# A change to a kernel

A Trainium2 kernel in raw Bass. Each change is traced through the code before it is run; then its result is given, and at the end why.

## The inputs

From the reference program:

~~~python
kernel_name = 'mk_hybrid_d1_jaxref_r8_7beba3'
~~~

The reference program's inputs, by name, type and shape:

~~~text
L0_attn_a_x: float32 [1, 2048, 128]
L0_attn_a_w_qkv: float32 [128, 3072]
L0_attn_a_w_gates: float32 [128, 16]
L0_attn_a_w_out: float32 [1024, 128]
L0_attn_b_wq_w: float32 [128, 128]
L0_attn_b_wq_b: float32 [128]
L0_attn_b_wk_w: float32 [128, 128]
L0_attn_b_wk_b: float32 [128]
L0_attn_b_wv_w: float32 [128, 128]
L0_attn_b_wv_b: float32 [128]
L0_attn_b_wo_w: float32 [128, 128]
L0_attn_b_wo_b: float32 [128]
L0_ffn_Wg_s: float32 [256, 128]
L0_ffn_Wu_s: float32 [256, 128]
L0_ffn_Wd_s: float32 [128, 256]
L0_ffn_Wg: float32 [8, 256, 128]
L0_ffn_Wu: float32 [8, 256, 128]
L0_ffn_Wd: float32 [8, 128, 256]
L0_ffn_Wr: float32 [8, 128]
L0_ffn_rb: float32 [8]
~~~

## The kernel

This version passes the check below. Parts that the changes do not touch are left out, as marked.

~~~python
from contextlib import ExitStack
import concourse.bass as bass
from concourse import mybir
F32 = mybir.dt.float32
F32R = mybir.dt.float32r
ACT = mybir.ActivationFunctionType
ALU = mybir.AluOpType
AX = mybir.AxisListType
P = 128
T = 2048
BLK = 512
NB = T // BLK
NT = T // P
# ... lines 14 to 18 left out
KT_PER_BLK = BLK // P
def spread(full, diagonal):
    n, out = len(full) + len(diagonal), []
    ends = [-(-(i + 1) * n // len(diagonal)) - 1 for i in range(len(diagonal))]
    full, diagonal = iter(full), iter(diagonal)
    for i in range(n):
        out.append(next(diagonal) if i in ends else next(full))
    return out
def steps_of_a_pair():
# ... lines 28 to 30 left out
    for qb in range(1, NB - 1):
        steps += spread(full(qb), diagonal(qb))
    a, b = diagonal(NB - 1), diagonal(0)
    return steps + spread(full(NB - 1), [a[0], b[0], a[1], a[2], b[1], a[3]]) + b[2:]
# ... lines 35 to 43 left out
def blk(b, n=BLK):
    return slice(b * n, (b + 1) * n)
class Semaphores:
    def __init__(self, nc, ctx):
        self.nc, self.ctx, self.of = nc, ctx, {}
    def __call__(self, part, name):
        if (part, name) not in self.of:
            self.of[part, name] = self.ctx.enter_context(self.nc.semaphore(f"{part}_{name}"))
# ... lines 52 to 59 left out
def layer_norm(nc, sems, part, x, xn, x_hi, x_lo, name, x_loaded=None, beside=None, router=None):
    Q = P // NB
    R, HALF = 2, BLK // 2
    S = 2
    with ExitStack() as ctx:
        sb = lambda n, s, d=F32: ctx.enter_context(nc.sbuf_tensor(f"{name}_{n}", s, d))
        sem = lambda n: sems(part, n)
# ... lines 67 to 72 left out
        centred = sb("centred", [P, T])
        squared = sb("squared", [P, T])
# ... lines 75 to 77 left out
        mean = ctx.enter_context(nc.psum_tensor(f"{name}_mean", [P, NB, BLK], F32))
        var = ctx.enter_context(nc.psum_tensor(f"{name}_var", [P, HALF], F32))
        spread = ctx.enter_context(nc.psum_tensor(f"{name}_spread", [P, S, BLK], F32))
        mean_at_ready, table_loaded, pick_r_ready = sem("mean_at_ready"), sem("table_loaded"), sem("pick_r_ready")
        const_ready, zero_ready, pick_ready, mean_ready, centred_ready = sem("const_ready"), sem("zero_ready"), sem("pick_ready"), sem("mean_ready"), sem("centred_ready")
        squared_ready, var_ready, std_ready = sem("squared_ready"), sem("var_ready"), sem("std_ready")
        rstd_ready, rstd_hi_ready, rstd_split, spread_ready = sem("rstd_ready"), sem("rstd_hi_ready"), sem("rstd_split"), sem("spread_ready")
        xn_ready, hi_ready = sem("xn_ready"), sem("hi_ready")
        if router:
            weights, probs = router
            logits = sb("logits", [P, NT, ROUTED])
            logits_ps = ctx.enter_context(nc.psum_tensor(f"{name}_logits_ps", [P, NT, ROUTED], F32))
            logits_computed, logits_ready = sem("logits_computed"), sem("logits_ready")
# ... lines 91 to 96 left out
        def _(pool):
            nc.gpsimd.memset(mean_of[:], 1.0 / P).then_inc(const_ready, 1)
            nc.gpsimd.memset(eps[:], EPS).then_inc(const_ready, 1)
# ... lines 100 to 104 left out
            nc.gpsimd.affine_select(out=pick[:], in_=pick[:], pattern=[[-Q, NB], [-1, R], [0, P]], compare_op=ALU.is_equal, fill=0.0,
                                    base=0, channel_multiplier=1).then_inc(pick_ready, 1)
# ... lines 107 to 111 left out
        def _(pe):
            pe.wait_ge(const_ready, 2)
# ... lines 114 to 119 left out
            for r in range(R):
                for b in range(NB):
                    nc.tensor.matmul(var[b * Q:(b + 1) * Q], mean_at[:, r], squared[:, blk(R * b + r, HALF)],
                                     start=(r == 0), stop=(r == R - 1), skip_group_check=True).then_inc(var_ready, 1)
            pe.wait_ge(pick_r_ready, 1)
            pe.wait_ge(rstd_split, 1)
            for b in range(NB):
                if b >= S:
                    pe.wait_ge(xn_ready, b - S + 1)
                for r in range(R):
                    out = spread[:, b % S, blk(r, HALF)]
                    nc.tensor.matmul(out, pick_r[:, b, r], rstd_hi[:], start=True, stop=False)
                    mm = nc.tensor.matmul(out, pick_r[:, b, r], rstd_lo[:], start=False, stop=True)
                mm.then_inc(spread_ready, 1)
            if router:
                pe.wait_ge(weights.router_loaded, 32)
                for t in range(NT):
                    pe.wait_ge(xn_ready, t * P // BLK + 1)
                    mm = nc.tensor.matmul(logits_ps[:, t], xn[:, blk(t, P)], weights.router[:], start=True, stop=True)
                mm.then_inc(logits_computed, 1)
        @block.scalar
        def _(act):
            act.wait_ge(const_ready, 2)
# ... lines 143 to 147 left out
            nc.scalar.copy(pick_r[:], pick[:]).then_inc(pick_r_ready, 1)
# ... lines 149 to 151 left out
            if x_hi is not None:
                for b in range(NB):
                    act.wait_ge(xn_ready, b + 1)
                    nc.scalar.copy(x_hi[:, blk(b)], xn[:, blk(b)]).then_inc(hi_ready, 1)
# ... lines 156 to 159 left out
        def _(dve):
            def rest(b):
                dve.wait_ge(hi_ready, b + 1)
                nc.vector.tensor_tensor(x_lo[:, blk(b)], xn[:, blk(b)], x_hi[:, blk(b)].bitcast(F32), ALU.subtract)
# ... lines 164 to 174 left out
            for b in range(NB):
                dve.wait_ge(spread_ready, b + 1)
                nc.vector.tensor_tensor(xn[:, blk(b)], centred[:, blk(b)], spread[:, b % S], ALU.mult).then_inc(xn_ready, 1)
# ... lines 178 to 181 left out
            if router:
                dve.wait_ge(logits_computed, 1)
                nc.vector.tensor_tensor(logits[:], logits_ps[:], weights.bias[:].unsqueeze(1).broadcast_to([P, NT, ROUTED]), ALU.add).then_inc(logits_ready, 1)
class AttentionWeights:
    def __init__(self, ctx, nc, sems, w_qkv):
        sb = lambda n, s, d=F32: ctx.enter_context(nc.sbuf_tensor(f"aw_{n}", s, d))
# ... lines 188 to 192 left out
        sb = lambda n, d=F32: ctx.enter_context(self.nc.sbuf_tensor(f"aw_{n}", [P, H * DH], d))
# ... lines 194 to 209 left out
def values_and_gates(nc, sems, xn, x_hi, x_lo, w, w_gates, v_dram, gate_dram):
# ... lines 211 to 214 left out
    with ExitStack() as ctx:
        sb = lambda n, s, d=F32: ctx.enter_context(nc.sbuf_tensor(f"vg_{n}", s, d))
        sem = lambda n: sems("vg", n)
        wg = sb("wg", [P, H])
        v_tile = sb("v_tile", [P, RV, VD])
        gate = sb("gate", [H, T])
        v_ps = ctx.enter_context(nc.psum_tensor("vg_v_ps", [P, NPS, BLK], F32))
        g_ps = ctx.enter_context(nc.psum_tensor("vg_g_ps", [H, 2, BLK], F32))
        wg_loaded = sem("wg_loaded")
        v_computed, v_copied_act, v_copied_dve = sem("v_computed"), sem("v_copied_act"), sem("v_copied_dve")
        g_computed, g_ready, stored = sem("g_computed"), sem("g_ready"), sem("stored")
        v_stored = [sem(f"v_stored{i}") for i in range(RV)]
# ... lines 227 to 241 left out
        def _(pe):
# ... lines 243 to 252 left out
            for b in range(NB):
                if b >= 2:
                    pe.wait_ge(g_ready, b - 1)
                nc.tensor.matmul(g_ps[:, b % 2], wg[:], xn[:, blk(b)], start=True, stop=True).then_inc(g_computed, 1)
        @block.scalar
        def _(act):
            for t in range(NT):
# ... lines 260 to 262 left out
                nc.scalar.copy(v_tile[:, t % RV, 0:HALF], v_ps[:, (2 * t) % NPS]).then_inc(v_copied_act, 1)
# ... lines 264 to 273 left out
def softcap_attention(nc, sems, x, x_hi, x_lo, weights, w_out, v_dram, gate_dram, den_dram, factor_dram):
# ... lines 275 to 279 left out
    with ExitStack() as ctx:
        sb = lambda n, s, d=F32: ctx.enter_context(nc.sbuf_tensor(f"at_{n}", s, d))
        psum = lambda n, s: ctx.enter_context(nc.psum_tensor(f"at_{n}", s, F32))
        sem = lambda n: sems("at", n)
        w_y = [sb(f"w_y{a}", [P, P]) for a in range(2)]
        q_hi = [[sb(f"q_hi{a}{h}", [P, T], F32R) for h in range(2)] for a in range(2)]
        q_lo = [[sb(f"q_lo{a}{h}", [P, T], F32R) for h in range(2)] for a in range(2)]
        k_hl = [[sb(f"k_hl{a}{h}", [P, T], F32R) for h in range(2)] for a in range(2)]
        v = [sb(f"v{a}", [P, NT, P]) for a in range(2)]
        capped = sb("capped", [P, 2, 2, BLK])
        probs = sb("probs", [P, RING, 2, BLK])
        psums = [sb(f"psums{a}", [P, 2, BLK]) for a in range(2)]
        ones = sb("ones", [P, DH])
        causal = sb("causal", [P, 2, P])
        den_row = sb("den_row", [P, 2, BLK])
        out_t = [sb(f"out_t{a}", [P, T]) for a in range(2)]
        factor_b = sb("factor_b", [P, T])
        den_r = sb("den_r", [P, 2 * T // P])
        gate_r = sb("gate_r", [P, 2 * T // P])
        rden = sb("rden", [P, 2 * T // P])
        factor = sb("factor", [P, 2 * T // P])
        scores = psum("scores", [P, 2, 2, BLK])
        o_ps = psum("o_ps", [P, 2, BLK])
        proj_ps = psum("proj_ps", [P, BLK])
        den_ps = psum("den_ps", [P, BLK])
        init_ready = sem("init_ready")
        proj_computed, proj_hi_ready, proj_ready = sem("proj_computed"), sem("proj_hi_ready"), sem("proj_ready")
        v_loaded, q_doubled = sem("v_loaded"), sem("q_doubled")
        scores_ready, tanh_done, exp_done, masked = sem("scores_ready"), sem("tanh_done"), sem("exp_done"), sem("masked")
        pv_done, summed, out_copied = sem("pv_done"), sem("summed"), sem("out_copied")
        den_computed, den_copied = sem("den_computed"), sem("den_copied")
        den_stored = [sem(f"den_stored{i}") for i in range(2)]
        den_loaded, rden_ready, factor_ready = sem("den_loaded"), sem("rden_ready"), sem("factor_ready")
        factor_stored, factor_loaded, normed, y_computed = sem("factor_stored"), sem("factor_loaded"), sem("normed"), sem("y_computed")
        w_y_loaded, y_added = sem("w_y_loaded"), sem("y_added")
        gate_loaded, gated, divided = sem("gate_loaded"), sem("gated"), sem("divided")
# ... lines 316 to 325 left out
        def rows_of(h):
            return slice(h * DH, (h + 1) * DH)
# ... lines 328 to 337 left out
        def queries(n):
            qb, j = STEPS[n]
            first = max(qb * BLK, j * P)
            return first, (qb + 1) * BLK - first, first - qb * BLK
        @block.sync
        def _(sp):
# ... lines 344 to 349 left out
            def factors(p, a, before):
                for stored in den_stored:
                    sp.wait_ge(stored, p * (16 * NB // 2))
                shape = dict(c=2 * T // P)
                sp.dma_start(den_r[:], den_dram[bass.ds(before, 1), 1:3].rearrange("a h (p c) -> (a h p) c", **shape)).then_inc(den_loaded, 16)
                sp.dma_start(gate_r[:], gate_dram[bass.ds(before, 1)].rearrange("a h (p c) -> (a h p) c", **shape)).then_inc(den_loaded, 16)
# ... lines 356 to 358 left out
                sp.dma_start(factor_dram.rearrange("h (p c) -> (h p) c", **shape), factor[:]).then_inc(factor_stored, 16)
                sp.wait_ge(factor_stored, p * 16)
                for h in range(2):
                    sp.dma_start(factor_b[h * DH:(h + 1) * DH, :], factor_dram[h:h + 1].broadcast_to([DH, T])).then_inc(factor_loaded, 16)
# ... lines 363 to 367 left out
            def pair(p, a, last):
# ... lines 369 to 378 left out
                if last:
                    sp.wait_ge(pv_done, p * NS)
                    for h in range(2):
                        sp.dma_start(gate_b[rows_of(h), :], gate_dram[p, h:h + 1].broadcast_to([DH, T])).then_inc(gate_loaded, 16)
# ... lines 383 to 397 left out
        def _(pe):
# ... lines 399 to 407 left out
            def outputs_of(p, g, a, n):
                qb, j = STEPS[n]
                _, width, at = queries(n)
                if DIAG[n]:
                    pe.wait_ge(masked, p * ND + sum(DIAG[:n]) + 1)
# ... lines 413 to 415 left out
                if j == 0:
                    wait(pe, out_copied, p * NB + PLACE[qb] - 1)
                for h in range(2):
                    last = nc.tensor.matmul(o_ps[h * DH:(h + 1) * DH, bank, at:BLK], v[a][:, j, h * DH:(h + 1) * DH],
                                            probs[:, n % RING, h, 0:width], start=(j == 0), stop=(n == LAST[qb]),
                                            skip_group_check=True)
# ... lines 422 to 434 left out
            def output_projection(p, a, b, last):
                if not last:
                    pe.wait_ge(proj_ready, (p + 1) * UNITS + sum(at <= n_of_y[b] for at in PROJ_AT))
# ... lines 438 to 443 left out
            def pair(p, a, last):
                for n in range(NS):
# ... lines 446 to 448 left out
                    elif not last:
# ... lines 450 to 454 left out
                    if n in PROJ_AT and not last:
# ... lines 456 to 458 left out
                        wait(pe, y_added, (p - 1) * NB + sum(at < n for at in Y_AT))
# ... lines 460 to 466 left out
                    elif not is_first(p):
# ... lines 468 to 483 left out
            for place, qb in enumerate(blocks_in_place()):
                pe.wait_ge(divided, place + 1)
                nc.tensor.matmul(scores[:, place // 2, place % 2], w_y[1][:], out_t[1][:, blk(qb)], start=True, stop=True).then_inc(y_computed, 1)
        @block.scalar
        def _(act):
# ... lines 489 to 507 left out
            for u in range(UNITS):
                act.wait_ge(proj_computed, u + 1)
                w, b = u // NB, u % NB
                for h in range(2):
                    leading = nc.scalar.copy((q_hi, k_hl)[w][0][h][rows_of(h), blk(b)], scores[rows_of(h), u // 2 % 2, u % 2])
# ... lines 513 to 519 left out
        def _(pool):
            def mask(p, g, n):
                pool.wait_ge(exp_done, g + 1)
                tile = probs[:, n % RING, :, 0:P]
                nc.gpsimd.tensor_tensor(tile, tile, causal[:], ALU.mult).then_inc(masked, 1)
            def normalise(p, a, b):
                if b == 0:
                    pool.wait_ge(factor_loaded, p * 32)
                    pool.wait_ge(out_copied, p * NB)
                part = factor_b[:, blk(b)]
                nc.gpsimd.tensor_tensor(part, out_t[1 - a][:, blk(b)], part, ALU.mult).then_inc(normed, 1)
# ... lines 531 to 540 left out
            nc.gpsimd.affine_select(out=causal[:], in_=causal[:], pattern=[[0, 2], [1, P]], compare_op=ALU.is_ge, fill=0.0,
                                    base=0, channel_multiplier=-1).then_inc(init_ready, 1)
# ... lines 543 to 545 left out
        def _(dve):
            def sum_probs(p, g, n):
                qb, j = STEPS[n]
                _, width, at = queries(n)
                if DIAG[n]:
                    dve.wait_ge(masked, p * ND + sum(DIAG[:n]) + 1)
                else:
                    dve.wait_ge(exp_done, g + 1)
                new, total = probs[:, n % RING, :, 0:width], psums[PLACE[qb] % 2][:, :, at:BLK]
# ... lines 555 to 576 left out
            def copy_outputs(p, a, qb):
# ... lines 578 to 580 left out
                nc.vector.tensor_copy(out_t[a][:, blk(qb)], o_ps[:, PLACE[qb] % 2]).then_inc(out_copied, 1)
# ... lines 582 to 589 left out
            def factors(p):
# ... lines 591 to 594 left out
                nc.vector.tensor_tensor(factor[:], rden[:], gate_r[:], ALU.mult).then_inc(factor_ready, 1)
# ... lines 596 to 610 left out
            def divide(qb):
                place, done = PLACE[qb], (PAIRS - 1) * NB + PLACE[qb] + 1
                rden, outputs = den_row[:, place % 2], out_t[1][:, blk(qb)]
# ... lines 614 to 618 left out
                nc.vector.tensor_tensor(rden, rden, gate_b[:, blk(qb)], ALU.mult).then_inc(gated, 1)
                dve.wait_ge(gated, place + 1)
                dve.wait_ge(out_copied, done)
                nc.vector.tensor_tensor(outputs, outputs, rden, ALU.mult).then_inc(divided, 1)
# ... lines 623 to 642 left out
CHUNKS = HID // P
UPB = EXPERTS * CHUNKS
RH = 6
# ... lines 646 to 648 left out
class MixtureWeights:
    def __init__(self, ctx, nc, sems):
        sb = lambda n, s, d=F32: ctx.enter_context(nc.sbuf_tensor(f"mw_{n}", s, d))
# ... lines 652 to 657 left out
        self.before = sb("before", [P, ROUTED, ROUTED])
# ... lines 659 to 664 left out
    def load(self, sp, wg_t, wu_t, wd_t, wr_t, rb):
        sp.dma_start(self.router[:], wr_t).then_inc(self.router_loaded, 16)
        sp.dma_start(self.bias[:], rb.unsqueeze(0).broadcast_to([P, ROUTED])).then_inc(self.router_loaded, 16)
# ... lines 668 to 671 left out
    def make_constants(self, pool):
# ... lines 673 to 675 left out
        self.nc.gpsimd.affine_select(out=self.before[:], in_=self.before[:], pattern=[[1, ROUTED], [-1, ROUTED]], compare_op=ALU.is_gt,
                                     fill=0.0, base=0, channel_multiplier=0).then_inc(self.before_ready, 1)
        self.nc.gpsimd.affine_select(out=self.ident[:], in_=self.ident[:], pattern=[[1, P]], compare_op=ALU.is_equal, fill=0.0,
                                     base=0, channel_multiplier=-1).then_inc(self.ident_ready, 1)
def experts(nc, sems, x, x_hi, x_lo, weights, probs, cw_dram, name, split):
    with ExitStack() as ctx:
        sb = lambda n, s, d=F32: ctx.enter_context(nc.sbuf_tensor(f"{name}_{n}", s, d))
        sem = lambda n: sems("ex", n)
# ... lines 684 to 689 left out
        silu = sb("silu", [P, RG, BLK])
        hid = sb("hid", [P, RG, BLK])
        hid_hi = sb("hid_hi", [P, RH, BLK], F32R)
        hid_lo = sb("hid_lo", [P, RH, BLK], F32R)
        weighted = sb("weighted", [P, RG, BLK])
        cw = sb("cw", [P, E, BLK])
        gate_ps = ctx.enter_context(nc.psum_tensor(f"{name}_gate_ps", [P, RG, BLK], F32))
        up_ps = ctx.enter_context(nc.psum_tensor(f"{name}_up_ps", [P, RG, BLK], F32))
        down_ps = ctx.enter_context(nc.psum_tensor(f"{name}_down_ps", [P, 1, BLK], F32))
        route_ps = ctx.enter_context(nc.psum_tensor(f"{name}_route_ps", [E * NT, P], F32))
        compared, step, cw_ready, cw_turned, cw_copied, stored = sem("compared"), sem("step"), sem("cw_ready"), sem("cw_turned"), sem("cw_copied"), sem("stored")
        w_hi_ready, w_split = sem("w_hi_ready"), sem("w_split")
        cw_loaded = [sem(f"cw_loaded{e}") for e in range(1, EXPERTS)]
        gate_ready, up_ready, silu_ready, hid_ready = sem("gate_ready"), sem("up_ready"), sem("silu_ready"), sem("hid_ready")
        hi_ready, lo_ready, down_ready, scaled, added = sem("hi_ready"), sem("lo_ready"), sem("down_ready"), sem("scaled"), sem("added")
# ... lines 705 to 711 left out
        def _(sp):
            def load(b, e):
                sp.dma_start(cw[:, e - 1], cw_dram[e - 1:e, bass.ds(b * BLK, BLK)].broadcast_to([P, BLK])).then_inc(cw_loaded[e - 1], 16)
# ... lines 715 to 724 left out
        def _(pe):
            def gate_up(b, i):
# ... lines 727 to 730 left out
                xs_hi, xs_lo = x_hi[:, bass.ds(b * BLK, BLK)], x_lo[:, bass.ds(b * BLK, BLK)]
# ... lines 732 to 737 left out
            def down(b, e):
                wait(pe, scaled, b * EXPERTS + e)
                for c in range(CHUNKS):
# ... lines 741 to 746 left out
                    mm = nc.tensor.matmul(down_ps[:, 0], hi, hid_lo[:, i % RH], start=False, stop=(c == CHUNKS - 1))
                mm.then_inc(down_ready, 1)
            def body(b, first, last):
                for i in range(UPB):
                    if i + LEAD < UPB:
                        gate_up(b, i + LEAD)
                    elif not last:
# ... lines 754 to 763 left out
        def _(act):
# ... lines 765 to 768 left out
            def lead_weights(e):
                act.wait_ge(weights.loaded[e], 48)
                nc.scalar.copy(weights.gu_hi[:, e], weights.gu[:, e]).then_inc(w_hi_ready, 1)
                nc.scalar.copy(weights.d_hi[:, e], weights.d[:, e]).then_inc(w_hi_ready, 1)
            def body(b, first, last):
                for i in range(UPB):
                    if i + 1 < UPB:
                        silu_of(b, i + 1)
                    elif not last:
# ... lines 778 to 780 left out
                    nc.scalar.copy(hid_hi[:, i % RH], hid[:, i % RG]).then_inc(hi_ready, 1)
# ... lines 782 to 789 left out
        def _(dve):
# ... lines 791 to 794 left out
            def hidden(b, i):
# ... lines 796 to 799 left out
                nc.vector.tensor_tensor(hid[:, i % RG], silu[:, i % RG], up_ps[:, i % RG], ALU.mult).then_inc(hid_ready, 1)
            def scale(b, e):
                wait(dve, down_ready, b * EXPERTS + e + 1)
                wait(dve, added, b * EXPERTS + e - RG + 1)
                if e == 0:
                    nc.vector.tensor_copy(weighted[:, e % RG], down_ps[:, 0]).then_inc(scaled, 1)
                else:
                    wait(dve, cw_loaded[e - 1], b * 16 + 16)
                    nc.vector.tensor_tensor(weighted[:, e % RG], cw[:, e - 1], down_ps[:, 0], ALU.mult).then_inc(scaled, 1)
            def body(b, first, last):
                for i in range(UPB):
                    if i + 1 < UPB:
                        hidden(b, i + 1)
                    elif not last:
                        hidden(b + 1, 0)
                    wait(dve, hi_ready, b * UPB + i + 1)
                    wait(dve, down_ready, b * EXPERTS + (i - RH) // CHUNKS + 1)
                    nc.vector.tensor_tensor(hid_lo[:, i % RH], hid[:, i % RG], hid_hi[:, i % RH].bitcast(F32), ALU.subtract).then_inc(lo_ready, 1)
                    if i % CHUNKS == 0 and i:
                        scale(b, i // CHUNKS - 1)
                    elif i == 0 and not first:
                        scale(b - 1, EXPERTS - 1)
                    if split and first and i % CHUNKS == 0 and i // CHUNKS + SPLIT_LEAD < EXPERTS:
                        rest_weights(i // CHUNKS + SPLIT_LEAD)
                if last:
                    scale(b, EXPERTS - 1)
            if split:
                for e in range(SPLIT_LEAD):
                    rest_weights(e)
            this = probs[:].unsqueeze(3).broadcast_to([P, NT, E, E])
            other = probs[:].unsqueeze(2).broadcast_to([P, NT, E, E])
            nc.vector.tensor_tensor(above[:], other, this, ALU.is_gt).then_inc(compared, 1)
            nc.vector.tensor_tensor(equal[:], other, this, ALU.is_equal).then_inc(compared, 1)
            dve.wait_ge(weights.before_ready, 1)
            dve.wait_ge(compared, 2)
            nc.vector.tensor_tensor(equal[:], equal[:], weights.before[:].unsqueeze(1).broadcast_to([P, NT, E, E]), ALU.mult).then_inc(step, 1)
            dve.wait_ge(step, 1)
            nc.vector.tensor_tensor(above[:], above[:], equal[:], ALU.add).then_inc(step, 1)
            dve.wait_ge(step, 2)
            nc.vector.tensor_reduce(rank[:], above[:], AX.X, ALU.add).then_inc(step, 1)
            dve.wait_ge(step, 3)
            nc.vector.scalar_tensor_tensor(out=cw_n[:].rearrange("p e t -> p t e"), in0=rank[:], scalar=float(TOP_K), in1=probs[:],
                                           op0=ALU.is_lt, op1=ALU.mult).then_inc(cw_ready, 1)
            dve.wait_ge(cw_turned, 1)
            nc.vector.tensor_copy(cw_t[:], route_ps[:]).then_inc(cw_copied, 1)
            hidden(0, 0)
            run_blocks(dve, body)
        @block.gpsimd
        def _(pool):
            for b in range(NB):
                for e in range(EXPERTS):
                    xs = x[:, blk(b)]
                    pool.wait_ge(scaled, b * EXPERTS + e + 1)
                    wait(pool, added, b * EXPERTS + e)
                    nc.gpsimd.tensor_tensor(xs, xs, weighted[:, e % RG], ALU.add).then_inc(added, 1)
HB = 16
DB = P // HB
PAD = 32
GROUPS = HB * PAD // P
PER_G = HB // GROUPS
STACK = 4
class LinearWeights:
    def __init__(self, ctx, nc, sems):
        sb = lambda n, s: ctx.enter_context(nc.sbuf_tensor(f"lw_{n}", s, F32))
        self.nat = sb("nat", [P, 3, P])
        self.bias_rep = sb("bias_rep", [P, 2, GROUPS])
        self.bq_c = sb("bq_c", [P, 1])
        self.bo_c = sb("bo_c", [P, 1])
        self.bkv_r = sb("bkv_r", [P, 2, P])
        self.loaded = sems("lw", "loaded")
    def load(self, sp, wq_t, wk_t, wv_t, bq, bq_groups, bk, bk_groups, bv, bo):
        for i, src in enumerate((wq_t, wk_t, wv_t)):
            sp.dma_start(self.nat[:, i], src).then_inc(self.loaded, 16)
        sp.dma_start(self.bq_c[:], bq.unsqueeze(1)).then_inc(self.loaded, 16)
        sp.dma_start(self.bo_c[:], bo.unsqueeze(1)).then_inc(self.loaded, 16)
        for i, src in enumerate((bq_groups, bk_groups)):
            for r in range(STACK):
                sp.dma_start(self.bias_rep[r * PAD:(r + 1) * PAD, i], src).then_inc(self.loaded, 16)
        for i, src in enumerate((bk, bv)):
            sp.dma_start(self.bkv_r[:, i], src.unsqueeze(0).broadcast_to([P, P])).then_inc(self.loaded, 16)
        sp.wait_ge(self.loaded, 16 * (7 + 2 * STACK))
def linear_attention(nc, sems, x, xn, w, wo_t):
    with ExitStack() as ctx:
        sb_in = lambda c, n, s, d=F32: c.enter_context(nc.sbuf_tensor(f"la_{n}", s, d))
# ... lines 884 to 899 stand in the diff
        units = [(b, kind, g) for b in range(NB) for kind, g in [("q_t", 0)] + [(kind, g) for g in range(GROUPS) for kind in "qk"]]
        NU = len(units)
        lo_steps = [sum({"q_t": 0, "q": 1, "k": 2}[kind] for _, kind, _ in units[:n + 1]) for n in range(NU)]
        KV_AFTER = {2 * t + 2: t for t in range(NT)}
        BANKS = 6
        with ExitStack() as c:
            w_rep = sb_in(c, "w_rep", [P, 2, GROUPS, STACK, PAD])
            qk_ps = psum(c, "qk_ps", [P, BANKS, BLK])
            kv_ps = psum(c, "kv_ps", [P, 2, BLK])
            block = c.enter_context(nc.Block())
            @block.gpsimd
            def _(pool):
                sems.clear(pool, "ln1", "ex")
                nc.gpsimd.memset(ones[:], 1.0).then_inc(const_ready, 1)
                pool.wait_ge(const_ready, 1)
                nc.gpsimd.affine_select(out=own_lo[:], in_=ones[:], pattern=[[-DB, HB]], compare_op=ALU.is_ge, fill=0.0,
                                        base=0, channel_multiplier=1).then_inc(own_lo_ready, 1)
# ... lines 917 to 929 stand in the diff
                    if t >= 2:
                        pe.wait_ge(kv_ready, t - 1)
                    nc.tensor.matmul(kv_ps[:, t % 2, 0:2 * P], xn[:, blk(t, P)], w.nat[:, 1:3].rearrange("p w d -> p (w d)"),
                                     start=True, stop=True).then_inc(kv_computed, 1)
                for n, (b, kind, g) in enumerate(units):
                    if n == 1:
                        pe.wait_ge(w_rep_ready, 2)
                    if n >= BANKS:
                        pe.wait_ge(qk_hi_ready, n - BANKS + 1)
                        pe.wait_ge(lo_ready, max(1, lo_steps[n - BANKS]))
                    weight = w.nat[:, 0] if kind == "q_t" else w_rep[:, "qk".index(kind), g].rearrange("p r d -> p (r d)")
                    nc.tensor.matmul(qk_ps[:, n % BANKS], weight, xn[:, blk(b)], start=True, stop=True).then_inc(qk_computed, 1)
                    if n in KV_AFTER:
                        keys_and_values(KV_AFTER[n])
            @block.scalar
            def _(act):
                for n, (b, kind, g) in enumerate(units):
                    act.wait_ge(qk_computed, n + 1)
                    if kind == "q_t":
                        out, bias = q_t[:, blk(b)], w.bq_c[:, 0:1]
                    else:
                        out, bias = (q_st if kind == "q" else k_st)[:, g, blk(b)], w.bias_rep[:, "qk".index(kind), g:g + 1]
                    nc.scalar.activation(out, qk_ps[:, n % BANKS], ACT.Identity, bias=bias).then_inc(qk_hi_ready, 1)
            @block.vector
            def _(dve):
                for i in range(2):
                    nc.vector.tensor_copy(w_rep[:, i], w.nat[:, i].rearrange("p (g d) -> p g d", g=GROUPS).unsqueeze(2)
                                          .broadcast_to([P, GROUPS, STACK, PAD])).then_inc(w_rep_ready, 1)
                dve.wait_ge(own_ready, 1)
                nc.vector.tensor_reduce(own_st[:], own[:].rearrange("p (r j) -> p j r", j=PER_G), AX.X, ALU.add).then_inc(own_st_ready, 1)
                def add_bias(t):
                    dve.wait_ge(kv_computed, t + 1)
                    nc.vector.tensor_tensor(kv_n[:, t], w.bkv_r[:], kv_ps[:, t % 2, 0:2 * P].rearrange("p (w d) -> p w d", w=2), ALU.add).then_inc(kv_ready, 1)
                for n, (b, kind, g) in enumerate(units):
                    if n in KV_AFTER:
                        add_bias(KV_AFTER[n])
                    if kind == "q_t":
                        continue
                    dve.wait_ge(qk_hi_ready, n + 1)
                    rows = [slice(2 * PAD, P)] if kind == "q" else [slice(PAD, 2 * PAD), slice(3 * PAD, P)]
                    for r in rows:
                        part = (q_st if kind == "q" else k_st)[r, g, blk(b)]
                        nc.vector.scalar_tensor_tensor(out=part, in0=qk_ps[r, n % BANKS], scalar=w.bias_rep[r, "qk".index(kind), g:g + 1],
                                                       in1=part.bitcast(F32), op0=ALU.add, op1=ALU.subtract).then_inc(lo_ready, 1)
# ... lines 974 to 995 stand in the diff
                                         start=True, stop=True).then_inc(scores_ready, 1)
                def outputs_of(t):
                    if t >= 2:
# ... lines 999 to 1023 stand in the diff
                            pe.wait_ge(state_ready, t)
                        nc.tensor.matmul(sums[:].rearrange("p h d -> p (h d)"), kv_n[:, t, 0], kv_n[:, t, 1], start=(t == 0),
                                         stop=True, skip_group_check=True).then_inc(sums_ready, 1)
                        scores_of(t + 1)
                    outputs_of(t)
                    if t % PER_Y == 0 and t > 0:
                        project(t // PER_Y - 1)
# ... lines 1031 to 1037 stand in the diff
                            act.wait_ge(out_ready, t - 1)
                        heads = slice(g * PER_G, (g + 1) * PER_G)
# ... lines 1040 to 1045 stand in the diff
                    m = masked[:, t % 2]
                    nc.gpsimd.affine_select(out=m, in_=m, pattern=[[0, HB], [1, P]], compare_op=ALU.is_ge, fill=0.0, base=0,
# ... lines 1048 to 1080 stand in the diff
def program(nc, x_t, w_qkv, w_gates, w_out, wq_t, bq, wk_t, bk, wv_t, bv, wo_t, bo, bq_groups, bk_groups, wg_t, wu_t, wd_t, wr_t, rb, out_t):
    dram = lambda n, s: nc.dram_tensor(n, s, F32).ap()
    v_dram = dram("v_dram", [PAIRS, P, NT, P])
    gate_dram = dram("gate_dram", [PAIRS, 2, T])
    den_dram = dram("den_dram", [PAIRS, 3, T])
    factor_dram = dram("factor_dram", [2, T])
    cw_dram = [dram(f"cw_dram{i}", [ROUTED, T]) for i in range(2)]
    with ExitStack() as ctx:
        sb_in = lambda c, n, s, d=F32: c.enter_context(nc.sbuf_tensor(n, s, d))
        parts_in = lambda c, n: (sb_in(c, f"{n}_hi", [P, T], F32R), sb_in(c, f"{n}_lo", [P, T], F32R))
        x = sb_in(ctx, "x", [P, T])
        sems = Semaphores(nc, ctx)
        x_loaded, out_stored = [sems("io", f"x_loaded{b}") for b in range(NB)], sems("io", "out_stored")
        with ExitStack() as c:
            x_hi, x_lo = parts_in(c, "a")
            aw = AttentionWeights(c, nc, sems, w_qkv)
            def load(sp):
                for b in range(NB):
                    sp.dma_start(x[:, blk(b)], x_t[:, blk(b)]).then_inc(x_loaded[b], 16)
                aw.load_v(sp)
                aw.load_pair(sp, 0)
            def split(dve):
                aw.split_v(dve)
                aw.split_pair(dve, 0)
            with ExitStack() as cv:
                xn = sb_in(cv, "xn_a", [P, T])
                aw.allocate_v(cv)
                layer_norm(nc, sems, "ln0", x, xn, x_hi, x_lo, "ln_a", x_loaded=x_loaded, beside={"sync": load, "vector": split})
                values_and_gates(nc, sems, xn, x_hi, x_lo, aw, w_gates, v_dram, gate_dram)
            softcap_attention(nc, sems, x, x_hi, x_lo, aw, w_out, v_dram, gate_dram, den_dram, factor_dram)
        sb = lambda n, s, d: sb_in(ctx, n, s, d)
        xn = sb("xn", [P, T], F32)
        weights = MixtureWeights(ctx, nc, sems)
        def mixture(i, split):
            with ExitStack() as c:
                x_hi, x_lo = parts_in(c, f"f{i}")
                probs = sb_in(c, f"probs{i}", [P, NT, ROUTED])
                beside = None
                if split:
                    weights.allocate_raw(c)
                    beside = {"sync": lambda sp: weights.load(sp, wg_t, wu_t, wd_t, wr_t, rb), "gpsimd": weights.make_constants}
                layer_norm(nc, sems, "ln1", x, xn, x_hi, x_lo, f"ln_f{i}", beside=beside, router=(weights, probs))
                experts(nc, sems, x, x_hi, x_lo, weights, probs, cw_dram[i], f"ex{i}", split)
        mixture(0, True)
        with ExitStack() as c:
            lw = LinearWeights(c, nc, sems)
            layer_norm(nc, sems, "ln0", x, xn, None, None, "ln_b",
                       beside={"sync": lambda sp: lw.load(sp, wq_t, wk_t, wv_t, bq, bq_groups, bk, bk_groups, bv, bo)})
            linear_attention(nc, sems, x, xn, lw, wo_t)
        mixture(1, False)
        with nc.Block() as block:
            @block.sync
            def _(sp):
                sp.dma_start(out_t, x[:]).then_inc(out_stored, 16)
                sp.wait_ge(out_stored, 16)
def kernel(**inputs):
    import numpy as np
    import concourse.bacc as bacc
    from concourse.bass_utils import run_bass_kernel_spmd
    a = {n.removeprefix("L0_"): np.asarray(v) for n, v in inputs.items()}
    turn = lambda v: np.ascontiguousarray(np.swapaxes(v, -1, -2))
    both = lambda n: turn(np.concatenate([a[f"ffn_{n}_s"][None], a[f"ffn_{n}"]]))
    arrays = {"x_t": turn(a["attn_a_x"][0]), "w_qkv": a["attn_a_w_qkv"], "w_gates": a["attn_a_w_gates"], "w_out": a["attn_a_w_out"]}
    for n in "qkvo":
        arrays[f"w{n}_t"] = turn(a[f"attn_b_w{n}_w"])
        arrays[f"b{n}"] = a[f"attn_b_w{n}_b"]
    for n in "qk":
        arrays[f"b{n}_groups"] = turn(a[f"attn_b_w{n}_b"].reshape(GROUPS, PAD))
    arrays |= {"wg_t": both("Wg"), "wu_t": both("Wu"), "wd_t": both("Wd"), "wr_t": turn(a["ffn_Wr"]), "rb": a["ffn_rb"]}
    arrays = {f"in_{n}": np.ascontiguousarray(v) for n, v in arrays.items()}
    nc = bacc.Bacc("TRN2", target_bir_lowering=False, num_devices=1)
    args = [nc.dram_tensor(n, v.shape, mybir.dt.from_np(v.dtype), kind="ExternalInput").ap() for n, v in arrays.items()]
    out = nc.dram_tensor("out_0", (P, T), F32, kind="ExternalOutput").ap()
    program(nc, *args, out)
    r = run_bass_kernel_spmd(nc, [arrays], core_ids=[0])
    return np.ascontiguousarray(r.results[0]["out_0"].T)[None]
~~~

## The check

Each version is built for the chip and then run in the instruction-level simulator with its race detector on. The run must end, and the outputs must be finite and agree with the reference within bounds. A version can fail by a data race, a semaphore race, a deadlock, NaN or inf, wrong values, a read of memory that it has not written, or a refusal by the build. The simulator fills memory that was never written with NaN and refuses most reads of bytes that still belong to an earlier tile. The race detector takes semaphore waits and drains, with what follows from them, as order. Queue order serves between TensorE's matmuls and transposes, except in the row-tile case below; on another engine it does not order a compute instruction's write after an earlier compute instruction's read, whatever the distance. It also counts as data races, when nothing orders them, two engines on one PSUM bank and 32-partition quadrant, reads included; two matmuls from different row tiles of one tiling mode into one bank and quadrant; and two Pool instructions in which different Q7 cores both read or both write the same 16 partitions, the cores being counted from each operand's start partition. A wait on an engine's compute instruction covers its earlier compute instructions. Most reads of SBUF or PSUM bytes last written under another tensor's name are refused, padding included.

## Change 1, to the kernel above

~~~diff
--- before.py
+++ after.py
@@ -884,16 +884,15 @@
         sb = lambda n, s, d=F32: sb_in(ctx, n, s, d)
         psum = lambda c, n, s: c.enter_context(nc.psum_tensor(f"la_{n}", s, F32))
         sem = lambda n: sems("la", n)
-        wo_pad = sb("wo_pad", [P, GROUPS, P])
+        wo = sb("wo", [P, P])
         q_t = sb("q_t", [P, T])
-        odd_out = sb("odd_out", [P, T])
         q_st = sb("q_st", [P, GROUPS, T], F32R)
         k_st = sb("k_st", [P, GROUPS, T], F32R)
         kv_n = sb("kv_n", [P, NT, 2, P])
         ones = sb("ones", [P, HB])
         own_lo, own = sb("own_lo", [P, HB]), sb("own", [P, HB])
         own_st = sb("own_st", [P, PER_G])
-        out_t = [xn[:].rearrange("p (g t) -> p g t", g=GROUPS), odd_out[:].rearrange("p (g t) -> p g t", g=GROUPS)]
+        out_t = sb("out_t", [P, 2, BLK])
         const_ready, w_rep_ready = sem("const_ready"), sem("w_rep_ready")
         wo_loaded, own_lo_ready, own_ready, own_st_ready = sem("wo_loaded"), sem("own_lo_ready"), sem("own_ready"), sem("own_st_ready")
         qk_computed, qk_hi_ready, lo_ready, kv_computed, kv_ready = sem("qk_computed"), sem("qk_hi_ready"), sem("lo_ready"), sem("kv_computed"), sem("kv_ready")
@@ -917,13 +916,13 @@
                 pool.wait_ge(own_lo_ready, 1)
                 nc.gpsimd.affine_select(out=own[:], in_=own_lo[:], pattern=[[DB, HB]], compare_op=ALU.is_gt, fill=0.0,
                                         base=DB, channel_multiplier=-1).then_inc(own_ready, 1)
-                nc.gpsimd.memset(wo_pad[:], 0.0).then_inc(const_ready, 1)
             @block.sync
             def _(sp):
-                sp.wait_ge(const_ready, 2)
                 for j in range(PER_G):
-                    sp.dma_start(wo_pad[j * PAD:j * PAD + DB], wo_t.rearrange("(g j d) e -> j d g e", g=GROUPS, j=PER_G)[j]).then_inc(wo_loaded, 16)
-                sp.wait_ge(wo_loaded, 16 * PER_G)
+                    for g in range(GROUPS):
+                        at, head = j * PAD + g * DB, g * PER_G + j
+                        sp.dma_start(wo[at:at + DB], wo_t[head * DB:(head + 1) * DB]).then_inc(wo_loaded, 16)
+                sp.wait_ge(wo_loaded, 16 * HB)
             @block.tensor
             def _(pe):
                 def keys_and_values(t):
@@ -974,22 +973,26 @@
         SB = HB * P // BLK
         scores_ready, scores_copied, q_x_ready, masked_ready = sem("scores_ready"), sem("scores_copied"), sem("q_x_ready"), sem("masked_ready")
         sums_ready, state_ready, out_ready, out_copied, y_ready, y_added = sem("sums_ready"), sem("state_ready"), sem("out_ready"), sem("out_copied"), sem("y_ready"), sem("y_added")
-        state_zeroed = sem("state_zeroed")
+        state_zeroed, v_wide_ready = sem("state_zeroed"), sem("v_wide_ready")
         PER_Y = BLK // P
         with ExitStack() as c:
             q_x = sb_in(c, "q_x", [P, 2, GROUPS, PER_G, P], F32R)
             masked = sb_in(c, "masked", [P, 2, HB, P])
-            state = sb_in(c, "state", [P, 2, HB, PAD])
+            state = sb_in(c, "state", [P, 2, P])
+            v_wide = sb_in(c, "v_wide", [P, 2, GROUPS * (P + DB)])
             scores = psum(c, "scores", [P, HB, P])
-            out_ps = psum(c, "out_ps", [P, 2, GROUPS, P])
+            out_ps = psum(c, "out_ps", [P, 2, P])
             sums = psum(c, "sums", [P, HB, DB])
             y_ps = psum(c, "y_ps", [P, BLK])
             block = c.enter_context(nc.Block())
             @block.tensor
             def _(pe):
                 def scores_of(t):
-                    pe.wait_ge(q_x_ready, t + 1)
                     for g in range(GROUPS):
+                        if t == 0:
+                            pe.wait_ge(q_x_ready, g + 1)
+                        elif g == 0:
+                            pe.wait_ge(q_x_ready, t + GROUPS)
                         if t > 0:
                             pe.wait_ge(scores_copied, (t - 1) * SB + g + 1)
                         nc.tensor.matmul(scores[:, g * PER_G:(g + 1) * PER_G], k_st[:, g, blk(t, P)], q_x[:, t % 2, g],
@@ -999,25 +1002,22 @@
                         pe.wait_ge(out_copied, t - 1)
                     if t > 0:
                         pe.wait_ge(state_ready, t)
-                    for g in range(GROUPS):
-                        nc.tensor.matmul(out_ps[:, t % 2, g], state[:, t % 2, g * PER_G:(g + 1) * PER_G].rearrange("p h d -> p (h d)"),
-                                         q_t[:, blk(t, P)], start=(g == 0), stop=False, skip_group_check=True)
+                    nc.tensor.matmul(out_ps[:, t % 2], state[:, t % 2], q_t[:, blk(t, P)], start=True, stop=False, skip_group_check=True)
+                    pe.wait_ge(v_wide_ready, t + 1)
                     pe.wait_ge(masked_ready, t + 1)
                     for g in range(GROUPS):
                         for j in range(PER_G):
                             h = g * PER_G + j
-                            mm = nc.tensor.matmul(out_ps[j * PAD:j * PAD + DB, t % 2, g], kv_n[:, t, 1, h * DB:(h + 1) * DB], masked[:, t % 2, h],
-                                                  start=False, stop=True, skip_group_check=True)
+                            mm = nc.tensor.matmul(out_ps[j * PAD:(j + 1) * PAD, t % 2], v_wide[:, t % 2, blk(h, PAD)], masked[:, t % 2, h],
+                                                  start=False, stop=(g == GROUPS - 1), skip_group_check=True)
                     mm.then_inc(out_ready, 1)
                 def project(b):
                     pe.wait_ge(out_copied, (b + 1) * PER_Y)
                     if b > 0:
                         pe.wait_ge(y_added, b)
-                    for g in range(GROUPS):
-                        mm = nc.tensor.matmul(y_ps[:], wo_pad[:, g], out_t[b % 2][:, g], start=(g == 0), stop=(g == GROUPS - 1))
-                    mm.then_inc(y_ready, 1)
+                    nc.tensor.matmul(y_ps[:], wo[:], out_t[:, b % 2], start=True, stop=True).then_inc(y_ready, 1)
                 scores_of(0)
-                pe.wait_ge(state_zeroed, 1)
+                pe.wait_ge(state_zeroed, 2)
                 for t in range(NT):
                     if t + 1 < NT:
                         if t > 0:
@@ -1031,7 +1031,12 @@
                 project(NB - 1)
             @block.scalar
             def _(act):
+                act.wait_ge(state_zeroed, 2)
                 for t in range(NT):
+                    if t >= 2:
+                        act.wait_ge(out_ready, t - 1)
+                    wide = v_wide[:, t % 2].rearrange("p (g x) -> p g x", g=GROUPS)[:, :, 0:P].rearrange("p g (j m) -> p g j m", j=PER_G)
+                    nc.scalar.copy(wide[:, :, :, 0:DB], kv_n[:, t, 1].rearrange("p (g j d) -> p g j d", g=GROUPS, j=PER_G)).then_inc(v_wide_ready, 1)
                     for g in range(GROUPS):
                         act.wait_ge(scores_ready, t * SB + g + 1)
                         if t >= 2 and g == 0:
@@ -1040,6 +1045,7 @@
                         nc.scalar.copy(masked[:, t % 2, heads], scores[:, heads]).then_inc(scores_copied, 1)
             @block.gpsimd
             def _(pool):
+                nc.gpsimd.memset(v_wide[:], 0.0).then_inc(state_zeroed, 1)
                 nc.gpsimd.memset(state[:], 0.0).then_inc(state_zeroed, 1)
                 for t in range(NT):
                     pool.wait_ge(scores_copied, (t + 1) * SB)
@@ -1048,33 +1054,36 @@
                                             channel_multiplier=-1).then_inc(masked_ready, 1)
             @block.vector
             def _(dve):
-                def spread(t):
+                def spread(t, groups=slice(0, GROUPS)):
                     if t >= 2:
                         dve.wait_ge(scores_ready, (t - 1) * SB)
-                    shape = [P, GROUPS, PER_G, P]
-                    nc.vector.tensor_tensor(q_x[:, t % 2], q_st[:, :, blk(t, P)].bitcast(F32).unsqueeze(2).broadcast_to(shape),
+                    shape = [P, groups.stop - groups.start, PER_G, P]
+                    nc.vector.tensor_tensor(q_x[:, t % 2, groups], q_st[:, groups, blk(t, P)].bitcast(F32).unsqueeze(2).broadcast_to(shape),
                                             own_st[:].unsqueeze(1).unsqueeze(3).broadcast_to(shape), ALU.mult).then_inc(q_x_ready, 1)
                 def add(b):
                     dve.wait_ge(y_ready, b + 1)
                     nc.vector.scalar_tensor_tensor(out=x[:, blk(b)], in0=y_ps[:], scalar=w.bo_c[:, 0:1], in1=x[:, blk(b)],
                                                    op0=ALU.add, op1=ALU.add).then_inc(y_added, 1)
-                spread(0)
+                for g in range(GROUPS):
+                    spread(0, slice(g, g + 1))
                 spread(1)
-                dve.wait_ge(state_zeroed, 1)
+                dve.wait_ge(state_zeroed, 2)
                 for t in range(NT):
                     if t + 1 < NT:
                         dve.wait_ge(sums_ready, t + 1)
                         if t > 0:
                             dve.wait_ge(out_ready, t)
-                        nc.vector.tensor_tensor(state[:, (t + 1) % 2, :, 0:DB], sums[:],
-                                                own[:].unsqueeze(2).broadcast_to([P, HB, DB]), ALU.mult).then_inc(state_ready, 1)
+                        nc.vector.tensor_tensor(state[:, (t + 1) % 2].rearrange("p (j g d) -> p g j d", g=GROUPS, j=PER_G),
+                                                sums[:].rearrange("p (g j) d -> p g j d", g=GROUPS),
+                                                own[:].rearrange("p (g j) -> p g j", g=GROUPS).unsqueeze(3).broadcast_to([P, GROUPS, PER_G, DB]),
+                                                ALU.mult).then_inc(state_ready, 1)
                     if t + 2 < NT:
                         spread(t + 2)
                     dve.wait_ge(out_ready, t + 1)
                     b = t // PER_Y
                     if b >= 2:
                         dve.wait_ge(y_ready, b - 1)
-                    nc.vector.tensor_copy(out_t[b % 2][:, :, blk(t % PER_Y, P)], out_ps[:, t % 2]).then_inc(out_copied, 1)
+                    nc.vector.tensor_copy(out_t[:, b % 2, blk(t % PER_Y, P)], out_ps[:, t % 2]).then_inc(out_copied, 1)
                     if t % PER_Y == 0 and t > 0:
                         add(t // PER_Y - 1)
                 add(NB - 1)
~~~

### Trace

1. Diff in order.
   - H1: `wo_pad` [P,4,128] becomes `wo` [P,128]; `odd_out` goes; `out_t` becomes its own SBUF tensor [P,2,512].
   - H2: the Pool memset of `wo_pad` and `sp.wait_ge(const_ready, 2)` go; 16 DMAs of [8,128] replace 4; the final wait becomes `16 * HB`.
   - H3: new semaphore `v_wide_ready`; `state` becomes [P,2,128]; new `v_wide` [P,2,544]; `out_ps` goes from [P,2,4,128] to [P,2,128]; `scores_of` waits differently on `q_x_ready`.
   - H4: one state matmul instead of four; the value matmuls are 32 columns wide from `v_wide`; one projection matmul; `state_zeroed` wait is 2.
   - H5: ScalarE fills `v_wide`.
   - H6: Pool zeroes `v_wide`.
   - H7: `spread(0)` is split in four; `state` is written through a permuted view; the copy-out goes to the new `out_t`.

2. H1/H2, constants. GROUPS = 16*32/128 = 4, PER_G = 4, DB = 8. Rows `at = j * PAD + g * DB`: j=0,g=0 gives 0..7; j=0,g=3 gives 24..31; j=3,g=3 gives 120..127. All 128 rows are covered, so no unwritten row of `wo` remains even though the memset went. The removed wait guarded only that memset. Sixteen increments of 16 make 256, and `sp.wait_ge(wo_loaded, 16 * HB)` waits for all of them inside the first Block. Pool's remaining `pool.wait_ge(const_ready, 1)` still has its one increment.

3. `v_wide` layout. Does the skewed view agree with the matmul's slices? The write goes to g*136 + j*32 + d, which is 32*(4g+j) + 8g + d. The read `blk(h, PAD)` covers 32h..32h+31 with h = 4g+j, so the eight values sit at offset 8g in the slice. For h=15 they are at 504..511, inside 544. The other 24 columns are zeros from `memset(v_wide[:], 0.0)`, and ScalarE always rewrites the same positions. Output row j*32 + 8g + d matches `wo`'s rows.

4. `state` layout. Column j*32 + g*8 + d receives `sums` head g*4+j times `own` of the same head; the view is "p (j g d) -> p g j d", the same order as both inputs. Every column is written, and state slot 0 at t=0 is zero from the memset. The state matmul has M=128 and `start=True`, so it opens all four quadrants before the value matmuls add to them.

5. `v_wide` synchronisation. ScalarE waits `state_zeroed` 2, reached only when both memsets are done. For t>=2 it waits `out_ready, t - 1`, so outputs_of(t-2) has finished reading the slot. PE waits `v_wide_ready, t + 1`. Could this new wait form a cycle? ScalarE at t=2 needs out_ready 1 from PE's trip 0, which needs masked tile 0 and v_wide 0 only, plus scores_of(1), which needs `scores_copied` of tile 0. ScalarE has passed these by then. No cycle follows.

6. `q_x_ready`. spread(0) gives counts 1..4, spread(1) gives 5, spread(t) gives t+4. scores_of(0) waits g+1; scores_of(t) waits `t + GROUPS` = t+4 at g=0. The last, t=15, waits 19 and the DVE produces 19. Buffer reuse is held by `scores_ready, (t - 1) * SB` with SB = 16*128/512 = 4.

7. `out_ps` banks. Before, a slot was 4*128*4 = 2048 bytes, a whole bank, so the two t slots lay in two banks. Now a slot is 128*4 = 512 bytes and the whole tensor is 1024 bytes. Unless the tensor straddles a bank boundary, slots 0 and 1 share one 2 KiB bank. The PSUM page of the Trainium skill says a TensorE write and a VectorE read in the same bank and quadrant at one time collide even at disjoint columns. Question: is DVE's copy of slot t-1 ordered with PE's outputs_of(t)?

8. PE side at t=1. outputs_of(1) has no `out_copied` wait (`if t >= 2`). Its waits are `state_ready, 1`, `v_wide_ready, 2`, `masked_ready, 2`. On DVE, trip 0 runs in this order: state write (state_ready 1), spread(2), `dve.wait_ge(out_ready, 1)`, then `tensor_copy(out_t..., out_ps[:, 0])`. So state_ready 1 comes before copy 0 and says nothing about it. `v_wide_ready` 2 comes from ScalarE at t=1, before any `out_ready` wait of that loop. `masked_ready` 2 follows scores of tile 1, whose q_x was made by spread(1) before DVE's loop.

   PE's earlier steps in trip 1 are the sums matmul after state_ready 1 and scores_of(2), which waits q_x_ready 6 from spread(2). That too precedes copy 0 in DVE order.

9. The opposite direction: copy 0 waits `out_ready` 1, which outputs_of(0) raises; it does not wait for outputs_of(1). So PE may write `out_ps[:, 1]`, rows 0..127, while DVE reads `out_ps[:, 0]`, rows 0..127: same bank, all four quadrants, unordered.

10. Middle trip, t=8: outputs_of(8) waits `out_copied, 7`, meaning copies 0..6; copy 7 is open, since state_ready 8 and q_x for tile 9 are both issued before copy 7. project(1) does wait `out_copied, 8`, but is called after outputs_of(8). At t=15 the wait is 14, leaving copy 14 open. The pair recurs at every trip. The two-slot scheme was sound only while the slots were separate banks, and no line printed restores an order.

11. Neighbours in PSUM. `scores` takes 8 KiB, `out_ps` 1 KiB, `sums` 512 bytes, `y_ps` 2 KiB. Whether the allocator packs `out_ps` and `sums` into one bank does not show; if so, more conflicts follow, and `start=True` would clear bits under the running `sums`. The verdict does not need it.

12. Column tiles: each value matmul has K=128 and writes 32 partitions, so all use the full row range; only column tiles differ, and queue order on TensorE serves. SBUF shrinks: 2 + 8 + 4 KiB of `wo_pad`, `odd_out` and `state` become 0.5 + 4 + 1 + 4.25 KiB. The ScalarE copy is a 3-free-dimension SBUF pattern in fp32, and Pool touches only SBUF.

13. `out_t` reuse: copies for block b>=2 wait `y_ready, b - 1`, so projection b-2 has finished with its slot. `add` and `y_added` are unchanged, so `y_ps` stays ordered.

14. Weighing: the arithmetic and the new semaphores hold. The fault met first should be the TensorE write of one `out_ps` slot beside the VectorE read of the other in the same bank, from t=1 on. Since order is judged through waits, it is present on any schedule. The forecast is a data race by PSUM bank conflict.

Verdict before the run: it fails with a data race (chance of passing: 4 in 100).

### Result

The version failed with a data race.

~~~text
PsumBankConflict: PSUM bank conflict (core 0): DVE READ(la_out_ps) and the earlier PE WRITE(la_out_ps) both use PSUM bank 4, partitions 0-31, and nothing orders them: the earlier instruction is PE instruction #3141 and engine DVE is only synchronized with PE instructions through #3135.
Prior Instruction I-10163 :  PE Matmult wait:S[la_state_ready]>=1 out=[dt.float32@la_out_ps_set+128:[[256, 128], [1, 128]]] in=[dt.float32@la_q_t_set+128:[[2048, 128], [1, 128]], dt.float32@la_state_set+128:[[256, 128], [1, 128]]] start_tensor_calc=True stop_tensor_calc=False tile_size=(128, 128) tile_position=(0, 0) 
Current Instruction I-10854 : DVE TensorCopy wait:S[la_out_ready]>=1 out=[dt.float32@la_out_t_set:[[1024, 128], [1, 128]]] in=[dt.float32@la_out_ps_set:[[256, 128], [1, 128]]]  update:S[la_out_copied]++1
~~~

## Trying a fix

Step 9 found this: the DVE read of `la_out_ps` at offset 0 and the PE write at `la_out_ps_set+128`, which waited only for `la_state_ready` 1, share bank 4. The cause is `out_ps` at [P, 2, P]; each slot needs its own bank, as `kv_ps` has.

~~~diff
--- before.py
+++ after.py
@@ -982,5 +982,5 @@
             v_wide = sb_in(c, "v_wide", [P, 2, GROUPS * (P + DB)])
             scores = psum(c, "scores", [P, HB, P])
-            out_ps = psum(c, "out_ps", [P, 2, P])
+            out_ps = psum(c, "out_ps", [P, 2, BLK])
             sums = psum(c, "sums", [P, HB, DB])
             y_ps = psum(c, "y_ps", [P, BLK])
@@ -1003,5 +1003,5 @@
                     if t > 0:
                         pe.wait_ge(state_ready, t)
-                    nc.tensor.matmul(out_ps[:, t % 2], state[:, t % 2], q_t[:, blk(t, P)], start=True, stop=False, skip_group_check=True)
+                    nc.tensor.matmul(out_ps[:, t % 2, 0:P], state[:, t % 2], q_t[:, blk(t, P)], start=True, stop=False, skip_group_check=True)
                     pe.wait_ge(v_wide_ready, t + 1)
                     pe.wait_ge(masked_ready, t + 1)
@@ -1009,5 +1009,5 @@
                         for j in range(PER_G):
                             h = g * PER_G + j
-                            mm = nc.tensor.matmul(out_ps[j * PAD:(j + 1) * PAD, t % 2], v_wide[:, t % 2, blk(h, PAD)], masked[:, t % 2, h],
+                            mm = nc.tensor.matmul(out_ps[j * PAD:(j + 1) * PAD, t % 2, 0:P], v_wide[:, t % 2, blk(h, PAD)], masked[:, t % 2, h],
                                                   start=False, stop=(g == GROUPS - 1), skip_group_check=True)
                     mm.then_inc(out_ready, 1)
@@ -1084,5 +1084,5 @@
                     if b >= 2:
                         dve.wait_ge(y_ready, b - 1)
-                    nc.vector.tensor_copy(out_t[:, b % 2, blk(t % PER_Y, P)], out_ps[:, t % 2]).then_inc(out_copied, 1)
+                    nc.vector.tensor_copy(out_t[:, b % 2, blk(t % PER_Y, P)], out_ps[:, t % 2, 0:P]).then_inc(out_copied, 1)
                     if t % PER_Y == 0 and t > 0:
                         add(t // PER_Y - 1)
~~~

With 512 fp32 values per slot, the two slots are two whole banks, and `out_copied, t - 1` again guards reuse of the same slot. PSUM needs four banks for `scores`, two for `out_ps`, and one each for `sums` and `y_ps`: eight, as before the change. No count moves. The remaining risk is a fault hidden behind the first, in the skewed `v_wide` or permuted `state` layout, whose indices check out, or in a left-out line. Chance of passing: 91 in 100.

The patched version passed the check.

The run confirms that whole-bank slots end the reported conflict and that no other fault was hidden behind it; it does not show the chip, where the patched version was not run. The patch cures the fault, adds no wait and keeps the overlap; the 4 KiB of `out_ps` is what it had before the change.

## Why change 1 failed

The rule that decides is in the check's text: two engines on one PSUM bank and 32-partition quadrant, reads included, count as a data race when nothing orders them; the Trainium skill's PSUM page says that two engines in one bank and quadrant at the same time collide even on disjoint columns, with an error status and mostly wrong data for the reader. Before the change, `[P, 2, GROUPS, P]` gave each slot 2048 bytes, so separate banks protected the copy of one slot beside the matmuls into the other. On a chip the copy and the matmuls would collide whenever the two overlap in time; this was not run.

The trace in hindsight. The forecast was right, by the right cause. Steps 7 to 9 decided it.

Step 5 is loose: "needs masked tile 0 and v_wide 0 only", plus `scores_copied`, leaves out `state_zeroed` 2 and `q_x_ready` 5 for `scores_of(1)`; both come from work before trip 0 of DVE's loop, so no cycle follows. Step 10's "The pair recurs at every trip" is too wide: it starts at t = 1, 15 of 16 trips.

The result settles that both slots lie in one bank. Step 11's sharing of a bank with `sums` stays an unseen allocator choice; in the patched version the two slots fill 4096 bytes, two whole banks if aligned.

To carry over. When a change shrinks a double-buffered PSUM tensor, recompute each slot's bytes against the 2 KiB bank: slots that kept two engines apart only by lying in different banks need, once they share a bank and a quadrant, either a wait or a size that gives each its own bank again, as in the patch.
